# A change to a kernel

A Trainium2 kernel in Tile. Each change is traced through the code before it is run; then its result is given, and at the end why.

## The inputs

From the reference program:

~~~python
kernel_name = 'mk_macaron_d2_jaxref_r4_a1a2ec'
~~~

The reference program's inputs, by name, type and shape:

~~~text
L0_attn_x: float32 [8, 512, 256]
L0_attn_Wv: float32 [256, 256]
L0_attn_Wk: float32 [256, 256]
L0_attn_bk: float32 [256]
L0_attn_Wq: float32 [256, 256]
L0_attn_bq: float32 [256]
L0_attn_Wo: float32 [256, 256]
L0_ffn_w_gate: float32 [704, 256]
L0_ffn_w_up: float32 [704, 256]
L0_ffn_w_down: float32 [256, 704]
L1_attn_wq: float32 [256, 256]
L1_attn_aq: float32 [16, 256]
L1_attn_bq: float32 [256, 16]
L1_attn_wk: float32 [256, 256]
L1_attn_ak: float32 [16, 256]
L1_attn_bk: float32 [256, 16]
L1_attn_wv: float32 [256, 256]
L1_attn_av: float32 [16, 256]
L1_attn_bv: float32 [256, 16]
L1_attn_wo: float32 [256, 256]
L1_attn_ao: float32 [16, 256]
L1_attn_bo: float32 [256, 16]
L1_ffn_gamma_x: float32 [256]
L1_ffn_gamma_slot: float32 [256]
L1_ffn_slot_embeds: float32 [8, 128, 256]
L1_ffn_w1: float32 [256, 1024]
L1_ffn_w2: float32 [1024, 256]
~~~

## The kernel

This version passes the check below. Parts that the changes do not touch are left out, as marked.

~~~python
from contextlib import ExitStack
import numpy as np
import concourse.bacc as bacc
import concourse.bass as bass
import concourse.tile as tile
from concourse import mybir
from concourse._compat import with_exitstack
from concourse.bass_utils import run_bass_kernel_spmd
from concourse.masks import make_identity
FP = mybir.dt.float32
BF = mybir.dt.bfloat16
I32 = mybir.dt.int32
AF = mybir.ActivationFunctionType
ALU = mybir.AluOpType
AX = mybir.AxisListType
PSUM = bass.MemoryType.PSUM
P = 128
D = 256
KD = D // P
S = 512
NT = S // P
FF = 704
FH = FF // 2
NFC = (FF + P - 1) // P
HEADS = 16
HD = D // HEADS
HPT = P // HD
RANK = 16
SLOTS = 1024
NS = SLOTS // P
HID = 1024
NH = HID // P
DECAY = 0.99
LN_EPS = 1e-5
NORM_EPS = 1e-12
QBLK = 16
SHRINK = 1.0 - 2.0**-22
FLOOR = 1.2 * 2.0**22
STEEP = (2.0**22 / 5.7) ** 0.5
WIDE = 5
NARROW = 6
XBUFS = 4
HIDS = 2
SLACK = 0.3
SHARE = {"front": 1.0, "back": 0.9, "experts": 1.15}
BEHIND = 60.0
AFTER = 40.0
class Meter:
    LOADS = {AF.Exp: "exp", AF.Gelu: "gelu", AF.Silu: "silu", AF.Sigmoid: "sigmoid"}
    HOP = 0.12
    BYTES, LANDS = 220e3, 1.4
    RUN = 0.0036
    STRETCH = 3.413
    HOLE = 0.3
    def __init__(self, nc):
        self._nc = nc
        self.at = dict.fromkeys(("PE", "DVE", "ACT", "POOL", "SP"), 0.0)
        self._written, self._used = {}, {}
        self._table, self._mode = None, None
        self.end, self.last = 0.0, None
        self.moved = 0.0
        self.far = set()
        self.stretch, self.worked, self.full = self.STRETCH, 0.0, False
        self.banks = set()
        self.holds = {"DVE": [], "POOL": []}
        self.kept, self.fill = None, None
        self.tensor = _Engine(self, "PE", nc.tensor)
        self.vector = _Engine(self, "DVE", nc.vector)
        self.scalar = _Engine(self, "ACT", nc.scalar)
        self.gpsimd = _Engine(self, "POOL", nc.gpsimd)
        self.sync = _Engine(self, "SP", nc.sync)
    def used(self, t):
        return self._used.get(t.tensor.name, 0.0)
    def not_before(self, t, at):
        for k in self._pieces(t):
            self._used[k] = (None, at)
    def _pieces(self, x):
        if x.tensor.name in self.far:
            return [(x.tensor.name, 0)]
        pitch, free = x.ap[0][0], x.ap[1:]
        first = x.offset % pitch if pitch else x.offset
        last = first + sum(s * (n - 1) for s, n in free)
        return [(x.tensor.name, k) for k in range(first // 512, last // 512 + 1)]
    def begins(self, engine, aps):
        at = self.at[engine]
        for x in aps:
            if x is aps[0] and x.tensor.name in self.far:
                continue
            for k in self._pieces(x):
                who, t = self._written.get(k, (engine, 0.0))
                at = max(at, t if who == engine else t + self.HOP)
        for k in self._pieces(aps[0]) if aps[0].tensor.name not in self.far else ():
            who, t = self._used.get(k, (engine, 0.0))
            at = max(at, t if who == engine else t + self.HOP)
        return at
    def emit(self, engine, op, call, args, kwargs):
        aps = [x for x in (*args, *kwargs.values()) if isinstance(x, bass.AP)]
        if engine == "DVE" and self.fill:
            while self.begins(engine, aps) > self.at[engine] + self.HOLE and self.fill():
                pass
        at, cost = self.begins(engine, aps), self.cost(engine, op, args, kwargs, aps)
        if self.shares(engine, op, aps):
            other = self.holds["POOL" if engine == "DVE" else "DVE"]
            for a, b in sorted(other):
                if a < at + cost and at < b:
                    at = b
            other[:] = [x for x in other if x[1] > at - 20.0]
            self.holds[engine].append((at, at + cost))
        cost *= self.slow(at, cost) if engine == "PE" else 1.0
        at += cost
        self.at[engine] = self.end = at
# ... lines 112 to 124 left out
    def shares(self, engine, op, aps):
        if engine == "DVE":
            ins = sum(x.tensor.name not in self.banks for x in aps[1:])
            return ins > 1 or (op == "tensor_scalar" and self.banks.isdisjoint(x.tensor.name for x in aps))
        return engine == "POOL" and len(aps) > 1
    def slow(self, at, cost):
        while at >= self.stretch:
            if self.worked < 0.05 * self.STRETCH:
                self.full = False
            elif self.worked > 0.9 * self.STRETCH:
                self.full = True
            self.stretch, self.worked = self.stretch + self.STRETCH, 0.0
        times = 1.0 if self.full else 2.0
        self.worked += cost * times
        return times
    def flush(self):
        kept, self.kept = self.kept, None
        for x in kept or ():
            self.emit(*x)
    def cost(self, engine, op, args, kwargs, aps):
# ... lines 145 to 162 left out
        if engine == "ACT":
            func = self.LOADS.get(args[2] if op == "activation" else None)
            swap = 1.3 if func and func != self._table else 0.0
            self._table = func or self._table
            return swap + 0.17 + 0.85 * n
        if engine == "DVE":
            if op == "reciprocal":
                return 0.19 + 6.3 * n
            if op == "tensor_scalar" and "accum_out" not in kwargs and self.banks.isdisjoint(x.tensor.name for x in aps):
                return 0.19 + 0.53 * n
            return 0.19 + 1.04 * n
        return (1.0 if ALU.pow in (*args, *kwargs.values()) else 0.4) + 2.1 * n
class _Engine:
    def __init__(self, meter, name, engine):
        self._meter, self._name, self._engine = meter, name, engine
    def __getattr__(self, op):
        call = getattr(self._engine, op)
        def emit(*args, **kwargs):
            m = self._meter
            if self._name == "PE" and m.kept:
                m.flush()
                m.kept = []
            if self._name != "PE" and m.kept is not None:
                m.kept.append((self._name, op, call, args, kwargs))
            else:
                m.emit(self._name, op, call, args, kwargs)
        return emit
class Lane:
    def __init__(self, name):
        self.name = name
        self.units = []
        self.gen = None
        self.banks, self.needs, self.token = "", (), False
        self.later = []
        self.spent = 0.0
        self.places = [0, 1]
        self.slabs, self.narrow, self.held = None, NARROW, None
class Chain:
    def __init__(self, steps, needs=(), places=None, first=False):
        self.steps, self.needs, self.places = list(steps), needs, places
        self.place = None
        self.ready = 0.0
        self.first = first
@with_exitstack
def macaron(ctx: ExitStack, tc: tile.TileContext, a: dict, out: bass.AP):
    nc = Meter(tc.nc)
    B = out.shape[0]
    const = ctx.enter_context(tc.tile_pool(name="const", bufs=1))
    xres = ctx.enter_context(tc.tile_pool(name="xres", bufs=1))
    small = ctx.enter_context(tc.tile_pool(name="small", bufs=6))
    psum = ctx.enter_context(tc.tile_pool(name="psum", bufs=1, space=PSUM))
    slab = ctx.enter_context(tc.tile_pool(name="slab", bufs=1))
    dram = ctx.enter_context(tc.tile_pool(name="dram", bufs=1, space=bass.MemoryType.DRAM))
    ctx.enter_context(tc.manual_schedule())
    W = D + 1
    free = {"p": [(0.0, k) for k in range(3)], "o": [(0.0, k) for k in range(2)]}
    taken, kept = [], {}
    def take(kind, name, shape, keep=False):
        at, slot = free[kind].pop(0)
        t = psum.tile(shape, FP, tag=f"{kind}{slot}", name=name, bufs=1)
        nc.not_before(t, at)
        nc.banks.add(t.tensor.name)
        if keep:
            kept[name] = kind, slot, t
        else:
            taken.append((kind, slot, t))
        return t
    def pair(name):
        return take("p", name, [P, 2, 512])
    def one(name, keep=False):
        return take("o", name, [P, 512], keep)
    def drop(name):
        taken.append(kept.pop(name))
    def settle():
        for kind, slot, t in taken:
            free[kind].append((nc.used(t), slot))
            free[kind].sort()
        taken.clear()
    def wide(lane, name, *shape):
        return shaped(lane.slabs.tile([P, 1104], FP, tag=f"wide_{lane.name}", name=name, bufs=WIDE), shape)
    def narrow(lane, name, *shape):
        return shaped(lane.slabs.tile([P, 512], FP, tag=f"narrow_{lane.name}", name=name, bufs=lane.narrow), shape)
    def shaped(t, shape):
        n = int(np.prod(shape))
        if len(shape) == 1:
            return t[:, :n]
        if len(shape) == 2:
            return t[:, :n].rearrange("p (a b) -> p a b", b=shape[1])
        return t[:, :n].rearrange("p (a b c) -> p a b c", b=shape[1], c=shape[2])
    xs = {}
    def load_x(b):
        xs[b] = xres.tile([P, NT, D], FP, tag="x", name=f"x{b}", bufs=XBUFS)
        nc.sync.dma_start(out=xs[b], in_=a["L0_attn_x"][b].rearrange("(c p) d -> p c d", p=P))
    def store_x(b):
        nc.sync.dma_start(out=out[b].rearrange("(c p) d -> p c d", p=P), in_=xs.pop(b))
    def weight(name, shape, src, pool=const):
        t = pool.tile(shape, FP, tag=name, name=name)
        nc.sync.dma_start(out=t, in_=src)
        return t
    def rows(src):
        return src.rearrange("(c p) d -> p c d", p=P)
    ident = const.tile([P, P], FP, tag="ident", name="ident")
    make_identity(tc.nc, ident)
    identb = const.tile([P, P], BF, tag="identb", name="identb")
    nc.vector.tensor_copy(identb, ident)
    causalb = const.tile([P, 2, P], BF, tag="causalb", name="causalb")
    causalT = const.tile([P, P], FP, tag="causalT", name="causalT")
    for t, pattern, cm in ((causalb, [[0, 2], [-1, P]], 1), (causalT, [[1, P]], -1)):
        nc.gpsimd.memset(t, 0.0)
        nc.gpsimd.affine_select(
            out=t, in_=t, pattern=pattern, compare_op=ALU.is_ge, fill=-1e30, base=0, channel_multiplier=cm
        )
    neghalf = const.tile([P, NS], FP, tag="neghalf", name="neghalf")
    nc.gpsimd.memset(neghalf, -0.5)
    nmx = []
    for u in range(2):
        t = const.tile([P, NT, P], FP, tag=f"nmx{u}", name=f"nmx{u}")
        nc.gpsimd.memset(t, 0.0)
        nmx.append(t)
    def power(src, n, name):
        r = small.tile([P, NS], FP, tag="power", name=name)
        nc.gpsimd.tensor_tensor(out=r[:, :n], in0=src, in1=neghalf[:, :n], op=ALU.pow)
        return r[:, :n]
    ys, numbers = {}, []
    def normalise(lane, b, tiles, unit):
        mixes = unit == "dispatch"
        ys.setdefault(b, {})
        numbers.append(b)
        nm = f"{unit[:3]}_{b}_{len(numbers)}"
        if mixes and not ys[b]:
            ys[b]["all"] = wide(lane, f"y_{nm}", NT, W)
            nc.gpsimd.memset(ys[b]["all"][:, :, D:], 1.0)
        for t in tiles:
            if mixes:
                ys[b][t] = ys[b]["all"][:, t, :D]
            elif unit == "ffn":
                y = narrow(lane, f"y_{nm}_{t}", 2, D)
                ys[b][t], ys[b]["room", t] = y[:, 0, :], y[:, 1, :]
            elif t % 2 == 0:
                y = narrow(lane, f"y_{nm}_{t}", 2, D)
                ys[b][t], ys[b][t + 1] = y[:, 0, :], y[:, 1, :]
        n = len(tiles)
        st = small.tile([P, NT, 6], FP, tag="st", name=f"st_{nm}")
        mv = small.tile([P, NT, 2], FP, tag="mv", name=f"mv_{nm}")
        cs = small.tile([P, NT], FP, tag="cs", name=f"cs_{nm}")
        scale = []
        def moments():
            for k, t in enumerate(tiles):
                nc.vector.bn_stats(out=st[:, k, :], in_=xs[b][:, t, :])
                nc.vector.bn_aggr(out=mv[:, k, :], in_=st[:, k, :])
            nc.vector.tensor_scalar(cs[:, :n], mv[:, :n, 1], LN_EPS, None, ALU.add)
            scale.append(power(cs[:, :n], n, f"rstd_{nm}"))
        def norm():
            rstd = scale.pop()
            nsq = small.tile([P, NT], FP, tag="nsq", name=f"nsq_{nm}")[:, :n]
            nc.vector.tensor_tensor(nsq, rstd, rstd, ALU.mult)
            nc.vector.tensor_tensor(nsq, nsq, mv[:, :n, 1], ALU.mult)
            nc.vector.tensor_scalar(nsq, nsq, float(D), NORM_EPS**2, ALU.mult, ALU.max)
            rn = power(nsq, n, f"rn_{nm}")
            c = small.tile([P, NT], FP, tag="c", name=f"c_{nm}")[:, :n]
            nc.vector.scalar_tensor_tensor(c, rstd, float(D) ** 0.5, rn, ALU.mult, ALU.mult)
            scale.append(c)
        def rows_of_tile(k, t, y):
            nc.vector.tensor_scalar(
                y, xs[b][:, t, :], mv[:, k, 0:1], scale[0][:, k : k + 1], ALU.subtract, ALU.mult
            )
        steps = [(None, moments)] + [(None, norm)] * mixes
        for k, t in enumerate(tiles):
            ys[b].setdefault("tokens", []).append(("y", nm, t))
            steps.append((("y", nm, t), lambda k=k, t=t, y=ys[b][t]: rows_of_tile(k, t, y)))
        lane.later.append(Chain(steps))
    def enter(lane, b, unit):
        yield "", (), None
        for t in range(0, NT, 2):
            normalise(lane, b, (t, t + 1), unit)
    def columns(lane, src, name):
        ps = pair(f"tr_{name}")
        for c in range(NT):
            for d in range(KD):
                nc.tensor.transpose(ps[:, d, c * P : (c + 1) * P], src[c][:, d * P : (d + 1) * P], ident)
        dst = wide(lane, f"yT_{name}", KD, S)
        nc.scalar.copy(dst, ps)
        return dst
    def quantise_steps(v, room, n, name, tiles):
        v3 = v.rearrange("p (n k) -> p n k", k=QBLK)
        big = room.bitcast(BF)
        t = {}
        def largest():
            t["scale"], t["rec"] = tiles(n, name)
            nc.vector.tensor_reduce(t["scale"], v3, AX.X, ALU.max, apply_absolute_value=True)
        def scales():
            nc.vector.tensor_scalar(t["scale"], t["scale"], -1.0 / 6.0, -1e-12, ALU.mult, ALU.min)
            nc.vector.reciprocal(t["rec"], t["scale"])
            nc.vector.tensor_scalar(t["rec"], t["rec"], -SHRINK, None, ALU.mult)
        def times(kind):
            nc.vector.tensor_tensor(v3, v3, t[kind].unsqueeze(2).to_broadcast([P, n, QBLK]), ALU.mult)
        def rounded(op):
            nc.vector.scalar_tensor_tensor(v, big, FLOOR, v, ALU.add, op)
        return [
            largest,
            scales,
            lambda: times("rec"),
            lambda: nc.scalar.activation(big, v, AF.Square, scale=STEEP),
            lambda: rounded(ALU.add),
            lambda: rounded(ALU.subtract),
            lambda: times("scale"),
        ]
    def run(steps):
        for step in steps:
            step()
    BLK = 32
    NB = P // BLK
    def sent(step):
        step.sent = True
        return step
    def through_hbm(turn, dst, n, name):
        t = {}
        def away():
            turn()
            t["d"] = d = dram.tile([P, NB, n], FP, tag=f"d{n}", name=f"d_{name}", bufs=6)
            nc.far.add(d.tensor.name)
            z = dst().rearrange("p (b n) -> p b n", b=NB)
            to = d.rearrange("(b i) a n -> i b a n", b=NB)
            for k in range(NB):
                nc.sync.dma_start(out=to[:, :, k, :], in_=z[BLK * k : BLK * (k + 1)])
        def back():
            nc.sync.dma_start(out=dst(), in_=t["d"].rearrange("p a n -> p (a n)"))
        return [away, sent(back)]
    def blocks(dst, src):
        nc.vector.transpose(dst, src)
    few = const.tile([P, BLK], FP, tag="few", name="few")
    nc.gpsimd.memset(few, 0.0)
    def spread_later(lane, fill_few, n, rows, needs, token, name):
        t = {}
        def away():
            z = small.tile([P, BLK], FP, tag="z", name=f"z_{name}", bufs=2)
            fill_few()
            nc.vector.transpose(z, few)
            t["d"] = d = dram.tile([n, P], FP, tag=f"row{n}", name=f"row_{name}", bufs=6)
            nc.far.add(d.tensor.name)
            for k in range(NB):
                nc.sync.dma_start(out=d[:, BLK * k : BLK * (k + 1)], in_=z[BLK * k : BLK * k + n, :])
        def back():
            row = t["d"].rearrange("(o n) p -> o (n p)", o=1)
            nc.sync.dma_start(out=rows(), in_=row.to_broadcast([P, n * P]))
        lane.later.append(Chain([(None, away), (token, sent(back))], needs, first=True))
    def quantise_later(lane, v, room, n, name, token, needs=()):
        def tiles(n, name):
            return [
                lane.held.tile([P, n], FP, tag=f"{kind}{n}_{lane.name}_{chain.place}", name=f"{kind}_{name}", bufs=1)
                for kind in ("scale", "rec")
            ]
        steps = quantise_steps(v, room, n, name, tiles)
        chain = Chain([(None, step) for step in steps[:-1]] + [(token, steps[-1])], needs, lane.places)
        lane.later.append(chain)
    def project(dst, yT, w, o):
        for d in range(KD):
            nc.tensor.matmul(dst, w[:, d, o * P : (o + 1) * P], yT[:, d, :], start=(d == 0), stop=(d == KD - 1))
    def project_tokens(dst, yT, w, tiles=range(NT)):
        for t in tiles:
            for d in range(KD):
                nc.tensor.matmul(
                    dst[:, t // 2, (t % 2) * D : (t % 2 + 1) * D],
                    yT[:, d, t * P : (t + 1) * P],
                    w[:, d, :],
                    start=(d == 0),
                    stop=(d == KD - 1),
                )
    def tokens(ps):
        return ps.rearrange("p u (c d) -> p (u c) d", c=2)
    w_in = const.tile([P, KD, 2 * FF], FP, tag="w_in", name="w_in")
    w_dn = const.tile([P, NFC, D], FP, tag="w_dn", name="w_dn")
    seT = const.tile([P, KD, SLOTS], FP, tag="seT", name="seT")
    w1g = const.tile([P, KD, HID], FP, tag="w1g", name="w1g")
    Wvo = const.tile([P, KD, D], FP, tag="Wvo", name="Wvo")
    dec = const.tile([P, S], FP, tag="dec", name="dec")
    half = const.tile([P, 2], FP, tag="half", name="half")
    mark = const.tile([P, 2], FP, tag="mark", name="mark")
    unmark = const.tile([P, 2], FP, tag="unmark", name="unmark")
    lora = {n: const.tile([P, KD, D], FP, tag=f"eff{n}", name=f"eff{n}") for n in "qkvo"}
    wt = {}
    def ffn_weights(prep):
        nw = 2 * FF // P
        full, rest = FF // P, FF % P
        gu = prep.tile([P, nw, D], FP, tag="gu", name="gu")
# ... lines 448 to 454 left out
        def room_of(n, name):
            return prep.tile([P, NT * D // 2], FP, tag="e", name=f"e_{name}", bufs=2)[:, : n // 2]
        def in_prep(n, name):
            return [prep.tile([P, n], FP, tag=f"{kind}{n}", name=f"{kind}_{name}") for kind in ("scale", "rec")]
# ... lines 459 to 469 left out
    def other_weights(lane, prep):
        nc.gpsimd.memset(w_dn[FF % P :, NFC - 1, :], 0.0)
        dn = prep.tile([P, KD, FF], FP, tag="dn", name="dn")
        nc.sync.dma_start(out=dn, in_=rows(a["L0_ffn_w_down"]))
        for d in range(KD):
            e = prep.tile([P, FF // 2], FP, tag=f"e{d}", name=f"e_dn_{d}")
# ... lines 476 to 498 left out
        WvT = prep.tile([P, KD, D], FP, tag="WvT", name="WvT")
        ps = one("tr_wv")
# ... lines 501 to 506 left out
        decls = prep.tile([P, NT - 1], FP, tag="decls", name="decls")
# ... lines 508 to 514 left out
        ps = one("wvo")
# ... lines 516 to 551 left out
        gxs = prep.tile([P, KD], FP, tag="gxs", name="gxs")
# ... lines 553 to 555 left out
        ss = prep.tile([P, NS], FP, tag="ss", name="ss")
        sq = prep.tile([P, KD, D], FP, tag="WvT", name="sq")[:, 0, :]
# ... lines 558 to 575 left out
        nm = f"f{tag}_{b}"
        y = ys.pop(b)
        yTs, hs, hTs = {}, {}, {}
        def rows_quantised(t):
            needs = [k for k in y["tokens"] if k[2] == t]
            quantise_later(lane, y[t], y["room", t][:, : D // 2], D // QBLK, f"x_{nm}_{t}", ("x", nm, t), needs)
        def rows_turned(t):
            ps = one(f"tr_{nm}_{t}")
            for d in range(KD):
                nc.tensor.transpose(ps[:, d * P : (d + 1) * P], y[t][:, d * P : (d + 1) * P], ident)
            yTs[t] = y["room", t].rearrange("p (d t) -> p d t", d=KD)
            nc.scalar.copy(yTs[t], ps[:, : KD * P].rearrange("p (d t) -> p d t", d=KD))
# ... lines 588 to 606 left out
        def hidden_turned(t):
            h = hs.pop(t).rearrange("p u n -> p (u n)")
            ps = pair(f"hTp_{nm}_{t}")
            for f in range(NFC):
                nc.tensor.transpose(ps[:, f // 4, (f % 4) * P : (f % 4 + 1) * P], h[:, f * P : (f + 1) * P], ident)
            hTs[t] = hT = wide(lane, f"hT_{nm}_{t}", NFC, P)
            nc.scalar.copy(hT, ps.rearrange("p u (c t) -> p (u c) t", c=4)[:, :NFC, :])
        def down(t):
            hT = hTs.pop(t)
            ps = one(f"dn_{nm}_{t}")
            for f in range(NFC):
                nc.tensor.matmul(ps[:, :D], hT[:, f, :], w_dn[:, f, :], start=(f == 0), stop=(f == NFC - 1))
            xv = xs[b][:, t, :]
            nc.vector.scalar_tensor_tensor(xv, ps[:, :D], 0.5, xv, ALU.mult, ALU.add)
            if after:
                normalise(lane, b, (t,), after)
# ... lines 623 to 640 left out
        nm = f"r_{b}"
        y = ys.pop(b)
        yield "p", tuple(y["tokens"]), ("yT", nm)
        yT = columns(lane, y, nm)
# ... lines 645 to 654 left out
        ps = pair(f"v_{nm}")
# ... lines 656 to 696 left out
    NQ = 4
    QS = SLOTS // NQ
    begun, slotted, drained, mixed = [], set(), set(), set()
    held = {}
    def dispatch(lane, b, tag, ep):
        nm = f"m{tag}_{b}"
# ... lines 703 to 705 left out
        yT = columns(lane, y, nm)
        lg = ep[f"lg{begun.index((b, tag)) % 2}"].tile([P, NS, S], FP, tag="lg", name=f"lg_{nm}")
        smax = small.tile([P, NS], FP, tag="smax", name=f"smax_{nm}", bufs=2)
        sums = small.tile([P, NS], FP, tag="sums", name=f"sums_{nm}", bufs=2)
        most = small.tile([P, NT], FP, tag="most", name=f"most_{nm}", bufs=2)
        eds, later, rb = {}, {}, {}
        def weights(h):
            def one_tile(j):
                jj = j % NT
                if jj == 0:
                    for g in range(2):
                        eds[h, g] = wide(lane, f"ed_{nm}_{h}_{g}", 2 * S)
                e = narrow(lane, f"e_{nm}_{j}", S)
                nc.scalar.activation(
                    e, lg[:, j, :], AF.Exp, bias=smax[:, j : j + 1], accum_out=sums[:, j : j + 1]
                )
                later[j] = e
            def turn(j):
                e = later.pop(j)
                for g in range(2):
                    v = eds[h, g].rearrange("p (b i n j) -> p n i b j", b=NB, i=2, n=NT)
                    blocks(v[:, j % NT], e[:, g * 2 * P : (g + 1) * 2 * P].rearrange("p (i b t) -> p i b t", i=2, b=NB))
            steps = []
            for j in range(h * NT, (h + 1) * NT):
                steps += [(None, lambda j=j: one_tile(j)), (None, lambda j=j: turn(j))]
            ways = [through_hbm(lambda: None, lambda g=g: eds[h, g], 2 * NT * BLK, f"ed_{nm}_{h}_{g}") for g in range(2)]
            last = steps.pop()[1]
            def all_away():
                last()
                for w in ways:
                    w[0]()
            steps.append((("away", nm, h), all_away))
            needs = (("lt", nm, 2 * h), ("lt", nm, 2 * h + 1))
            lane.later.append(Chain(steps, needs, first=True))
            for g in range(2):
                lane.later.append(Chain([(("ed", nm, h, g), ways[g][1])], (("away", nm, h),)))
            def room():
                if h not in rb:
                    rb[h] = narrow(lane, f"rb_{nm}_{h}", S)
                return rb[h]
            def over():
                nc.vector.reciprocal(few[:, :NT], sums[:, h * NT : (h + 1) * NT])
            spread_later(lane, over, NT, room, (("away", nm, h),), ("rb", nm, h), f"rb_{nm}_{h}")
        for h in range(2):
            for g in (2 * h, 2 * h + 1):
                yield "p", (("yT", nm),), ("lt", nm, g)
                ps = pair(f"lt_{nm}_{g}")
                for c in range(2):
                    project(ps[:, c, :], yT, seT, 2 * g + c)
                for c in range(2):
                    j = 2 * g + c
# ... lines 757 to 764 left out
        def highest(j):
            if j == 1:
                top.append(narrow(lane, f"top_{nm}", S))
            nc.vector.tensor_tensor(top[0], lg[:, 0, :] if j == 1 else top[0], lg[:, j, :], ALU.max)
        lane.later.append(
            Chain(
                [(("top", nm) if j == NS - 1 else None, lambda j=j: highest(j)) for j in range(1, NS)],
                (("lt", nm, 1), ("lt", nm, 3)),
            )
        )
        yield "o", (("top", nm),), ("most", nm)
        ps = one(f"nm_{nm}")
        for i in range(NT):
            nc.tensor.transpose(ps[:, i * P : (i + 1) * P], top[0][:, i * P : (i + 1) * P], ident)
        nc.vector.tensor_reduce(
            most, ps.rearrange("p (i n) -> p i n", i=NT), AX.X, ALU.max, negate=True
        )
        tms = []
        def room_tm():
            if not tms:
                tms.append(narrow(lane, f"tm_{nm}", S))
            return tms[0]
        def mosts():
            nc.vector.tensor_copy(few[:, :NT], most)
        spread_later(lane, mosts, NT, room_tm, (("most", nm),), ("nm", nm), f"nm_{nm}")
        def less(j):
            hs = lg[:, j : j + 2, :]
            nc.vector.tensor_tensor(hs, hs, tms[0].unsqueeze(1).to_broadcast([P, 2, S]), ALU.add)
        def combine(j):
            hs = lg[:, j : j + 2, :]
            nc.scalar.activation(hs, hs, AF.Exp)
        lane.later.append(
            Chain(
                [(None, lambda j=j: less(j)) for j in range(0, NS, 2)]
                + [(("cw", nm) if j == NS - 2 else None, lambda j=j: combine(j)) for j in range(0, NS, 2)],
                (("nm", nm), ("away", nm, 0), ("away", nm, 1)),
            )
        )
        slTs = {}
        def slots(h, d):
            ps = one(f"sl_{nm}_{h}_{d}")
            for i in range(NT):
                nc.tensor.matmul(
                    ps,
                    y["all"][:, i, d * P : (d + 1) * P],
                    eds[h, i // 2].rearrange("p (a i n j) -> p i n a j", a=NB, i=2, n=NT)[:, i % 2],
                    start=(i == 0),
                    stop=(i == NT - 1),
                )
            if d == 0:
                slTs[h] = ep["slT"].tile([P, KD, S], FP, tag="slT", name=f"slT_{nm}_{h}", bufs=2)
            nc.vector.tensor_tensor(slTs[h][:, d, :], ps, rb[h], ALU.mult)
        while begun.index((b, tag)) and begun[begun.index((b, tag)) - 1] not in drained:
            yield None, (), None
        for h in range(2):
# ... lines 820 to 822 left out
        held[b, tag] = slTs, lg
        slotted.add((b, tag))
    def experts(lane, b, tag, ep):
        nm = f"e{tag}_{b}"
        slTs, lg = held.pop((b, tag))
        proc = ep["proc"].tile([P, NS, W], FP, tag="proc", name=f"proc_{nm}")
        nc.gpsimd.memset(proc[:, :, D:], 2.0)
        for q in range(NQ):
            hids = []
            for m in range(NH // 4):
                yield "p", tuple(("slT", b, tag, q // 2, d) for d in range(KD)), ("h", nm, q, m)
                ps = pair(f"h_{nm}_{q}_{m}")
                for c in range(4):
# ... lines 836 to 843 left out
                hid = ep["hid"].tile([P, 4, QS], FP, tag="hid", name=f"hid_{nm}_{q}_{m}", bufs=HIDS)
                nc.scalar.activation(hid, ps.rearrange("p u (c n) -> p (u c) n", c=2), AF.Gelu)
                hids.append(hid)
            if q == NQ - 1:
                drained.add((b, tag))
            yield "o", (("h", nm, q, 0), ("h", nm, q, 1)), ("p", nm, q)
            ps = one(f"p_{nm}_{q}")
            for n in range(NH):
                for c in range(2):
                    nc.tensor.matmul(
                        ps[:, c * D : (c + 1) * D],
                        hids[n // 4][:, n % 4, c * P : (c + 1) * P],
                        wt["2"][:, n, :],
                        start=(n == 0 and c == 0),
                        stop=(n == NH - 1 and c == 1),
                    )
            nc.scalar.copy(proc[:, 2 * q : 2 * q + 2, :D], ps.rearrange("p (c d) -> p c d", c=2))
        for i in range(NT):
            yield "o", tuple(("p", nm, q) for q in range(NQ)) + (("cw", f"m{tag}_{b}"),), None
            po = one(f"mo_{nm}_{i}")
            for j in range(NS):
                nc.tensor.matmul(
                    po[:, :W], lg[:, j, i * P : (i + 1) * P], proc[:, j, :], start=(j == 0), stop=(j == NS - 1)
                )
            rs = small.tile([P, 1], FP, tag="rsc", name=f"rs_{nm}_{i}")
            nc.vector.reciprocal(rs, po[:, D:W])
            xv = xs[b][:, i, :]
            nc.vector.scalar_tensor_tensor(xv, po[:, :D], rs, xv, ALU.mult, ALU.add)
        mixed.add((b, tag))
        if tag == 2:
            store_x(b)
    NG = HPT // 2
    VW = HD + 1
    def attention(lane, b, after):
        nm = f"a_{b}"
        y = ys.pop(b)
        va = wide(lane, f"va_{nm}", NT * HEADS * VW + 16)
        nc.gpsimd.memset(va, 1.0)
        yield "p", tuple(y["tokens"]), ("yT", nm)
        yT = columns(lane, y, nm)
        qv, kv = {}, {}
        def qk(o):
            ps = pair(f"qk_{nm}_{o}")
            project(ps[:, 0, :], yT, lora["q"], o)
            project(ps[:, 1, :], yT, lora["k"], o)
            for u in range(2):
                q_ = narrow(lane, f"qv_{nm}_{o}_{u}", S)
                k_ = narrow(lane, f"kv_{nm}_{o}_{u}", S)
                nc.scalar.activation(k_, ps[:, 1, :], AF.Identity, scale=unmark[:, u : u + 1], bias=mark[:, u : u + 1])
                nc.vector.tensor_scalar(q_, ps[:, 0, :], half[:, u : u + 1], None, ALU.mult)
                qv[2 * o + u], kv[2 * o + u] = q_, k_
        yield "p", (("yT", nm),), ("qk", nm, 0)
        qk(0)
        yield "p", (("yT", nm),), ("v", nm)
        ps = pair(f"v_{nm}")
        project_tokens(ps, yT, lora["v"])
        for u in range(2):
            for c in range(2):
                nc.scalar.copy(
                    va[:, (2 * u + c) * HEADS * VW : (2 * u + c + 1) * HEADS * VW].rearrange("p (h e) -> p h e", e=VW)[
                        :, :, :HD
                    ],
                    ps[:, u, c * D : (c + 1) * D].rearrange("p (h e) -> p h e", e=HD),
                )
        cx = wide(lane, f"cx_{nm}", NT, D)
        def rows_of(r):
            return slice(32 * r, 32 * (r + 1))
        by_query = (((0, 0), (2, P)), ((3, 0),), ((1, 0),))
        by_key = (((0, 0),), ((1, 0), (3, S - P)), ((2, 0),))
        NK = len(by_key)
        def four(name, lhs, rhs, parts, mask, between=lambda: None):
            ps = [pair(f"{name}_{g}") for g in range(2)]
            bank = [ps[r // 2][:, r % 2, :] for r in range(NG)]
            for k, (ls, rs, to, _) in enumerate(parts):
                for r in range(NG):
                    nc.tensor.matmul(
                        bank[r][:, to], lhs[rows_of(r), ls], rhs[rows_of(r), rs], start=(k == 0), stop=mask is None and k == len(parts) - 1
                    )
            between()
            if mask is None:
                return ps
            first, n = parts[0][3], len(parts)
            for r in range(NG):
                if n == 1:
                    at, m = bank[r][:, first : first + P], mask[:, 0, :]
                else:
                    step = (parts[1][3] - first) // P
                    at, m = bank[r].rearrange("p (c k) -> p c k", k=P)[:, first // P :: step, :], mask
                nc.tensor.matmul(at, identb, m, start=False, stop=True)
            return ps
        def masked(ps, starts, by):
            for c in starts:
                own = ps[:, :, c : c + P]
                nc.vector.tensor_tensor(own, own, by.unsqueeze(1).to_broadcast([P, 2, P]), ALU.add)
        def largest(n, k):
            u = n % 2
            parts = []
            for i, c in by_query[k]:
                w = (i + 1) * P
                parts.append((slice(i * P, w), slice(0, w), slice(c, c + w), c + w - P))
            ps = four(f"s_{nm}_{n}_{k}", qv[n], kv[n], parts, causalb)
            for g in range(2):
                for i, c in by_query[k]:
                    cols = nmx[u][:, i, :].rearrange("p (r f) -> p r f", f=32)
                    nc.vector.tensor_reduce(
                        cols[:, 2 * g : 2 * g + 2, HD * (1 - u)],
                        ps[g][:, :, c : c + (i + 1) * P],
                        AX.X,
                        ALU.max,
                        negate=True,
                    )
        def lower(n):
            ps = one(f"mx_{nm}_{n}")
            for i in range(NT):
                nc.tensor.transpose(ps[:, i * P : (i + 1) * P], nmx[n % 2][:, i, :], ident)
            nc.vector.tensor_tensor(qv[n], qv[n], ps, ALU.add)
        def weights(n, k, between=lambda: None):
            parts, end = [], 0
            for j, c in by_key[k]:
                end = c + S - j * P
                parts.append((slice(j * P, (j + 1) * P), slice(j * P, S), slice(c, end), c))
            return four(f"st_{nm}_{n}_{k}", kv[n], qv[n], parts, None, between), end
        def exponentials(n, k, ps, end):
            pT = []
            for g in range(2):
                t = wide(lane, f"pT_{nm}_{n}_{k}_{g}", 2, S)
                masked(ps[g], [c for _, c in by_key[k]], causalT)
                nc.scalar.activation(t[:, :, :end], ps[g][:, :, :end], AF.Exp)
                pT.append(t)
            return pT
        def values(n, k, pc, pT):
            o, u = divmod(n, 2)
            for j, c in by_key[k]:
                for r in range(NG):
                    at = (j * HEADS + o * HPT + 2 * r + u) * VW
                    nc.tensor.matmul(
                        pc[rows_of(r), j * P :],
                        va[:, at : at + 32],
                        pT[r // 2][:, r % 2, c : c + S - j * P],
                        start=(j == 0),
                        stop=(k == NK - 1),
                    )
        def tokens_again(n, ctxT):
            o, u = divmod(n, 2)
            ps = one(f"ct_{nm}_{n}")
            for i in range(NT):
                nc.tensor.transpose(ps[:, i * P : (i + 1) * P], ctxT[:, i * P : (i + 1) * P], ident)
            p4 = ps.rearrange("p (i r f) -> p i r f", i=NT, f=32)
            rs = small.tile([P, NT, NG], FP, tag="rs16", name=f"rs_{nm}_{n}")
            nc.vector.reciprocal(rs, p4[:, :, :, HD])
            for i in range(NT):
                nc.vector.tensor_tensor(
                    cx[:, i, o * P : (o + 1) * P].rearrange("p (r v e) -> p v r e", v=2, e=HD)[:, u],
                    p4[:, i, :, :HD],
                    rs[:, i, :].unsqueeze(2).to_broadcast([P, NG, HD]),
                    ALU.mult,
                )
        N = 2 * KD
        for k in range(NK):
            yield "pp", (("qk", nm, 0),), ("s", nm, 0, k)
            largest(0, k)
        yield "o", tuple(("s", nm, 0, k) for k in range(NK)), ("q", nm, 0)
        lower(0)
        ctxT = None
        for n in range(N):
            if ctxT is not None:
                yield "o", (("ctx", nm, n - 1),), ("cx", nm, n - 1)
                tokens_again(n - 1, ctxT)
            for k in range(NK):
                if k == 0:
                    yield "ppo", (("q", nm, n), ("v", nm)), ("st", nm, n, k)
                    ps, end = weights(n, k)
                    pc = one(f"c_{nm}_{n}", keep=True)
                else:
                    yield "pp", (("q", nm, n), ("st", nm, n, k - 1)), ("st", nm, n, k)
                    ps, end = weights(n, k, lambda: values(n, k - 1, pc, pT))
                pT = exponentials(n, k, ps, end)
                if n == 1 and k == 0:
                    yield "p", (("yT", nm),), ("qk", nm, 1)
                    qk(1)
                if n + 1 < N:
                    yield "pp", (("qk", nm, (n + 1) // 2),), ("s", nm, n + 1, k)
                    largest(n + 1, k)
            yield "", (("st", nm, n, NK - 1), ("v", nm)), ("ctx", nm, n)
            values(n, NK - 1, pc, pT)
            ctxT = narrow(lane, f"ctx_{nm}_{n}", S)
            nc.scalar.copy(ctxT, pc)
            drop(f"c_{nm}_{n}")
            if n + 1 < N:
                yield "o", tuple(("s", nm, n + 1, k) for k in range(NK)), ("q", nm, n + 1)
                lower(n + 1)
        yield "o", (("ctx", nm, N - 1),), ("cx", nm, N - 1)
        tokens_again(N - 1, ctxT)
        yield "p", tuple(("cx", nm, n) for n in range(N)), ("cxT", nm)
        cxT = columns(lane, [cx[:, t, :] for t in range(NT)], f"cx_{nm}")
        for g in range(NT // 2):
            yield "o", (("cxT", nm),), None
            ps = one(f"o_{nm}_{g}")
            for t in (2 * g, 2 * g + 1):
                for d in range(KD):
                    nc.tensor.matmul(
                        ps[:, (t % 2) * D : (t % 2 + 1) * D],
                        cxT[:, d, t * P : (t + 1) * P],
                        lora["o"][:, d, :],
                        start=(d == 0),
                        stop=(d == KD - 1),
                    )
            xv = xs[b][:, 2 * g : 2 * g + 2, :]
            nc.vector.tensor_tensor(xv, xv, ps.rearrange("p (c d) -> p c d", c=2), ALU.add)
            normalise(lane, b, (2 * g, 2 * g + 1), after)
    done = {}
    def go(lane, chain):
        if chain.places is not None and chain.place is None:
            chain.place = chain.places.pop(0)
        token, step = chain.steps.pop(0)
        step()
        chain.ready = nc.end + (nc.HOP if nc.last != "DVE" else 0.0)
        if token:
            done[token] = nc.end
        if not chain.steps:
            lane.later.remove(chain)
            if chain.places is not None:
                chain.places.append(chain.place)
    def is_sent(chain):
        return getattr(chain.steps[0][1], "sent", False)
    def since(chain):
        if any(t not in done for t in chain.needs):
            return None
        return max([chain.ready] + [done[t] for t in chain.needs])
    def put_off(by):
        found = []
        for lane in lanes:
            for chain in sorted(lane.later, key=lambda c: not c.first):
                free_place = chain.places is None or chain.place is not None or chain.places
                at = since(chain)
                if not is_sent(chain) and at is not None and at <= by and free_place:
                    found.append((lane, chain))
                    break
        return min(found, key=lambda x: (not x[1].first, x[0].spent), default=None)
    def to_send():
        found = [
            (since(chain), n, lane, chain)
            for n, lane in enumerate(lanes)
            for chain in lane.later
            if is_sent(chain) and since(chain) is not None
        ]
        return min(found, key=lambda x: x[:2], default=(float("inf"), 0, None, None))
    def fill():
        found = put_off(nc.at["DVE"])
        if found:
            nc.fill = None
            go(*found)
            nc.fill = fill
        return bool(found)
    def advance(lane):
        while True:
            if lane.gen is None:
                if not lane.units or not lane.units[0][0]():
                    return False
                lane.gen = lane.units.pop(0)[1](lane)
            if lane.token is not False:
                return True
            nxt = next(lane.gen, None)
            if nxt is None:
                lane.gen = None
                continue
            lane.banks, lane.needs, token = nxt
            if lane.banks is None:
                return False
            lane.token = token
            return True
    def begins(lane):
        at = 0.0
        for kind in "po":
# ... lines 1118 to 1120 left out
            if n:
                at = max(at, free[kind][n - 1][0])
        for t in lane.needs:
            if t not in done:
                return None
            at = max(at, done[t])
        return at + nc.HOP
    def emit(lane):
        busy = nc.at["PE"]
        token, lane.token = lane.token, False
        late, lane.later, nc.kept = lane.later, [], []
        nxt = next(lane.gen, None)
        late, lane.later = lane.later, late
        nc.fill = fill
        nc.flush()
        nc.fill = None
        lane.later += late
        if token:
            done[token] = nc.end
# ... lines 1140 to 1143 left out
        else:
            lane.banks, lane.needs, lane.token = nxt
            if lane.banks is None:
                lane.token = False
    def drive(until=lambda: False):
        while not until():
            live = [lane for lane in lanes if advance(lane)]
            if not live and not any(lane.later for lane in lanes):
                break
            least = min((lane.spent for lane in live), default=0.0)
# ... lines 1154 to 1168 left out
            if ready:
                emit(min(ready, key=lambda lane: lane.spent))
                continue
            first = min((when[lane.name] for lane in able), default=float("inf"))
            soonest = min(
                (since(c) for lane in lanes for c in lane.later if not is_sent(c) and since(c) is not None),
# ... lines 1175 to 1185 left out
    def always():
        return True
    def loading(b):
        def unit(lane):
            yield "", (), None
            load_x(b)
        return unit
    def front(b):
        return [
            (always, lambda lane: enter(lane, b, "ffn")),
            (always, lambda lane: ffn(lane, b, 0, "retention")),
            (always, lambda lane: retention(lane, b, "ffn")),
            (always, lambda lane: ffn(lane, b, 2, "dispatch")),
            (room_to_mix, lambda lane: dispatch(lane, b, 1, ep)),
        ]
    def back(b):
        return [
            (lambda: (b, 1) in mixed, lambda lane: enter(lane, b, "attention")),
            (always, lambda lane: attention(lane, b, "dispatch")),
            (room_to_mix, lambda lane: dispatch(lane, b, 2, ep)),
        ]
    def room_to_mix():
        return len(begun) < len(mixed) + 2 and f"lg{len(begun) % 2}" in ep
    ep = {}
    lanes = [Lane(name) for name in SHARE]
    for lane, b in zip(lanes, range(2)):
        lane.slabs, lane.held = slab, small
        lane.units = front(b)
    lanes[1].spent = BEHIND
    with tc.tile_pool(name="prep", bufs=1) as prep:
# ... lines 1216 to 1219 left out
    ep["lg0"] = ep["slT"] = ctx.enter_context(tc.tile_pool(name="mix", bufs=1))
    with tc.tile_pool(name="early", bufs=1) as early:
# ... lines 1222 to 1229 left out
    ep["lg1"] = ep["hid"] = ep["proc"] = ctx.enter_context(tc.tile_pool(name="experts", bufs=1))
# ... lines 1231 to 1242 left out
_TRANSPOSED = [f"L1_attn_{m}{n}" for m in "wb" for n in "qkvo"]
def _constants():
    t = np.arange(P, dtype=np.float64)
    ahead = t[None, :] - t[:, None]
    own = np.arange(P)[:, None] // HD == np.arange(HPT)[None, :]
    return {
        "decay_T": np.where(ahead >= 0, DECAY ** np.maximum(ahead, 0), 0.0),
        "decay_first": np.broadcast_to(DECAY**t, (P, P)),
        "decay_last": (DECAY ** (P - 1 - t) * DECAY)[:, None],
        "head_mask": np.where(own, HD**-0.5, 0.0),
    }
def kernel(**inputs):
# ... lines 1255 to 1261 left out
    args = {
        name: nc.dram_tensor(f"in_{name}", v.shape, mybir.dt.from_np(v.dtype), kind="ExternalInput").ap()
        for name, v in arrays.items()
    }
    out = nc.dram_tensor("out_0", inputs["L0_attn_x"].shape, FP, kind="ExternalOutput").ap()
# ... lines 1267 to 1271 left out
~~~

## The check

Each version is built for the chip and then run in the instruction-level simulator with its race detector on. The run must end, and the outputs must be finite and agree with the reference within bounds. A version can fail by a data race, a semaphore race, a deadlock, NaN or inf, wrong values, a read of memory that it has not written, or a refusal by the build. The simulator fills memory that was never written with NaN and refuses most reads of bytes that still belong to an earlier tile. Tile gives a tile its slot at its first write; tiles of one tag take their slots in the order in which the code first writes them, while other ready work may be reordered; a deadlock over slots is found when the kernel is built.

## Change 1, to the kernel above

~~~diff
--- before.py
+++ after.py
@@ -274,11 +274,6 @@
         )
     neghalf = const.tile([P, NS], FP, tag="neghalf", name="neghalf")
     nc.gpsimd.memset(neghalf, -0.5)
-    nmx = []
-    for u in range(2):
-        t = const.tile([P, NT, P], FP, tag=f"nmx{u}", name=f"nmx{u}")
-        nc.gpsimd.memset(t, 0.0)
-        nmx.append(t)
     def power(src, n, name):
         r = small.tile([P, NS], FP, tag="power", name=name)
         nc.gpsimd.tensor_tensor(out=r[:, :n], in0=src, in1=neghalf[:, :n], op=ALU.pow)
@@ -881,7 +876,7 @@
         nc.gpsimd.memset(va, 1.0)
         yield "p", tuple(y["tokens"]), ("yT", nm)
         yT = columns(lane, y, nm)
-        qv, kv = {}, {}
+        qv, kv, nmx = {}, {}, {}
         def qk(o):
             ps = pair(f"qk_{nm}_{o}")
             project(ps[:, 0, :], yT, lora["q"], o)
@@ -936,27 +931,38 @@
                 own = ps[:, :, c : c + P]
                 nc.vector.tensor_tensor(own, own, by.unsqueeze(1).to_broadcast([P, 2, P]), ALU.add)
         def largest(n, k):
-            u = n % 2
             parts = []
+            if k == 0:
+                nmx[n] = small.tile([P, BLK], FP, tag="nmx", name=f"nmx_{nm}_{n}")
+                nc.gpsimd.memset(nmx[n], 0.0)
             for i, c in by_query[k]:
                 w = (i + 1) * P
                 parts.append((slice(i * P, w), slice(0, w), slice(c, c + w), c + w - P))
             ps = four(f"s_{nm}_{n}_{k}", qv[n], kv[n], parts, causalb)
             for g in range(2):
                 for i, c in by_query[k]:
-                    cols = nmx[u][:, i, :].rearrange("p (r f) -> p r f", f=32)
                     nc.vector.tensor_reduce(
-                        cols[:, 2 * g : 2 * g + 2, HD * (1 - u)],
+                        nmx[n][:, : NG * NT].rearrange("p (r i) -> p r i", i=NT)[:, 2 * g : 2 * g + 2, i],
                         ps[g][:, :, c : c + (i + 1) * P],
                         AX.X,
                         ALU.max,
                         negate=True,
                     )
         def lower(n):
-            ps = one(f"mx_{nm}_{n}")
-            for i in range(NT):
-                nc.tensor.transpose(ps[:, i * P : (i + 1) * P], nmx[n % 2][:, i, :], ident)
-            nc.vector.tensor_tensor(qv[n], qv[n], ps, ALU.add)
+            t = {}
+            def away():
+                z = small.tile([P, BLK], FP, tag="z", name=f"z_mx_{nm}_{n}", bufs=2)
+                nc.vector.transpose(z, nmx.pop(n))
+                t["d"] = d = dram.tile([NG * NT, P], FP, tag="rows", name=f"mx_{nm}_{n}", bufs=6)
+                nc.far.add(d.tensor.name)
+                for k in range(NB):
+                    nc.sync.dma_start(out=d[:, BLK * k : BLK * (k + 1)], in_=z[BLK * k : BLK * k + NG * NT, :])
+            def back():
+                nc.sync.dma_start(
+                    out=qv[n][HD * (1 - n % 2) :: 32, :], in_=t["d"].rearrange("(r i) p -> r (i p)", i=NT)
+                )
+            needs = tuple(("s", nm, n, k) for k in range(NK))
+            lane.later.append(Chain([(None, away), (("q", nm, n), sent(back))], needs, first=True))
         def weights(n, k, between=lambda: None):
             parts, end = [], 0
             for j, c in by_key[k]:
@@ -1002,8 +1008,9 @@
         for k in range(NK):
             yield "pp", (("qk", nm, 0),), ("s", nm, 0, k)
             largest(0, k)
-        yield "o", tuple(("s", nm, 0, k) for k in range(NK)), ("q", nm, 0)
         lower(0)
+        yield "pp", (("qk", nm, 0),), ("s", nm, 1, 0)
+        largest(1, 0)
         ctxT = None
         for n in range(N):
             if ctxT is not None:
@@ -1018,20 +1025,20 @@
                     yield "pp", (("q", nm, n), ("st", nm, n, k - 1)), ("st", nm, n, k)
                     ps, end = weights(n, k, lambda: values(n, k - 1, pc, pT))
                 pT = exponentials(n, k, ps, end)
-                if n == 1 and k == 0:
+                if n == 0 and k == 1:
                     yield "p", (("yT", nm),), ("qk", nm, 1)
                     qk(1)
-                if n + 1 < N:
-                    yield "pp", (("qk", nm, (n + 1) // 2),), ("s", nm, n + 1, k)
-                    largest(n + 1, k)
+                m, l = n + 1 + (k + 1) // NK, (k + 1) % NK
+                if m < N:
+                    yield "pp", (("qk", nm, m // 2),), ("s", nm, m, l)
+                    largest(m, l)
+                    if l == NK - 1:
+                        lower(m)
             yield "", (("st", nm, n, NK - 1), ("v", nm)), ("ctx", nm, n)
             values(n, NK - 1, pc, pT)
             ctxT = narrow(lane, f"ctx_{nm}_{n}", S)
             nc.scalar.copy(ctxT, pc)
             drop(f"c_{nm}_{n}")
-            if n + 1 < N:
-                yield "o", tuple(("s", nm, n + 1, k) for k in range(NK)), ("q", nm, n + 1)
-                lower(n + 1)
         yield "o", (("ctx", nm, N - 1),), ("cx", nm, N - 1)
         tokens_again(N - 1, ctxT)
         yield "p", tuple(("cx", nm, n) for n in range(N)), ("cxT", nm)
~~~

### Trace

1. The diff, hunk by hunk.
 - Constants: the two zeroed `nmx{u}` tiles in `const`, [P, 4, 128], go.
 - `attention`: `nmx` becomes a local dict.
 - `largest`: a `small` tile [P, 32], tag "nmx", is zeroed at k == 0, and each reduce writes column r*4+i.
 - `lower`: the transpose in an "o" bank and the vector add go. A chain takes their place: `nc.vector.transpose` into a "z" tile, four DMAs to a DRAM tile "rows" [16, 128], and one DMA into four rows of `qv[n]`.
 - Prologue: the "o" yield before `lower(0)` goes, and `largest(1, 0)` is added.
 - Loop: `qk(1)` moves from n == 1, k == 0 to n == 0, k == 1; the `largest` calls run one step further ahead; `lower(m)` follows l == NK-1.
 - Loop end: the old `lower(n + 1)` yield goes.

2. Reduce output. `nmx[n][:, : NG * NT]` is [P, 16], viewed as r by i with i = 4; `[:, 2 * g : 2 * g + 2, i]` is [P, 2]. The input `ps[g][:, :, c : c + (i + 1) * P]` is [P, 2, w], so a reduction over X gives [P, 2]. `by_query` covers i = 0 and 2, then 3, then 1. All 16 columns are therefore written over three steps, and the memset fills columns 16 to 31, which the transpose reads. No column is read unwritten.

3. Is the layout right after the 32x32 block transposes? The Trainium skill's VectorE page states that the engine transposes independent 32x32 blocks. So z[32k + j, i'] = nmx[32k + i', j]. The DMA `d[:, BLK * k : BLK * (k + 1)]` from `z[BLK * k : BLK * k + NG * NT, :]` gives d[j, 32k + i'], i.e. row j = r*4+i over tokens p. `"(r i) p -> r (i p)"` gives [4, 512], head r by query token. That agrees with the old transposed columns.

4. Does overwriting replace the old add correctly? The target is `qv[n][HD * (1 - n % 2) :: 32, :]`. For n = 0 it is partitions 16, 48, 80, 112; for n = 1 it is 0, 32, 64, 96. The old columns `cols[..., HD * (1 - u)]` landed on those same partitions. The query is scaled by `half[:, u]`, whose fill is in lines left out; the name, and the pairing with `mark`/`unmark`, suggest zeros there. Dim 0 alone steps partitions, which is the legal form for a DMA. Values close on that reading.

5. Ordering of the chain. Its needs are the three tokens ("s", nm, n, k). `emit` sets `done[token]` after the flush, so all reduces are issued before `away`. `weights(n)` still needs ("q", nm, n), set when `back` is issued. Tile orders the transpose, the DRAM write and read, the row write after the score matmuls' reads, and the later reads. `m` and `n` are function arguments, so no closure drifts.

6. Loop trips. After the prologue `largest(0, 0..2)`, `lower(0)` and `largest(1, 0)` are done. n=0,k=0: m=1, l=1. n=0,k=1: m=1, l=2, then `lower(1)`. n=0,k=2: m=2, l=0. n=1,k=0: m=2, l=1. n=2,k=2: m=4, skipped. Every (m, l) up to (3, 2) occurs once. `largest(2, 0)` needs `qv[2]` at n=0,k=2, which explains the earlier `qk(1)`.

7. Small-tile slots. At most nmx[n+1] and nmx[n+2] are live per attention while head n runs, against six slots in `small`. "z" has the existing shape and two slots. SBUF shrinks by 4096 bytes per partition and grows by 6 x 128. Space closes.

8. Can the moved `qk(1)` find its narrow slots? `narrow` allocates tag `narrow_{lane.name}` with `bufs=lane.narrow`. `Lane` sets `self.narrow` to `NARROW = 6`, and the printed setup changes `lane.slabs` and `lane.held` but not `lane.narrow`. Each `qk(o)` makes four such tiles: `k_` and `q_` for u = 0 and 1.

9. The count in the passing version: two y tiles (two tokens each) and kv0, qv0, kv1, qv1 fill six. The y tiles die after `columns`. ctx_0 takes one of them. At n = 1, k = 0 `qk(1)` comes after `weights(1, 0)`: kv0 and qv0 have had their last read in `weights(0, 2)`, and ctx_0 its last in `tokens_again(0, ...)`. Free: kv0, qv0, ctx_0's slot and the other y slot, exactly four, with kv1 and qv1 live. It fits with nothing spare.

10. The count after the change: `qk(1)` runs at n == 0, k == 1, after `weights(0, 1)`. Still ahead in program order are `weights(0, 2)`, which reads `kv[0]` and `qv[0]`, and `weights(1, 0..2)` and `largest(1, 2)`, which read kv1 and qv1. Four slots are held, so two are free, the old y slots. First writes go kv2, qv2, kv3, qv3. kv2 and qv2 take the two; kv3 needs a slot while all six are held: kv0, qv0, kv1, qv1, kv2, qv2.

11. Could some release come first? kv2 and qv2 are first read by `largest(2, 0)`, emitted at n=0,k=2 or later. The earliest release among the six is kv0/qv0 by `weights(0, 2)` on TensorE. It is yielded after `qk(1)` and after `largest(1, 2)` in the same generator, so it is issued later.

12. Can TensorE reach `weights(0, 2)` while kv3 waits? ScalarE is held at `nc.scalar.activation(k_, ...)` for u = 1, and VectorE is held at the `q_` for u = 1, which needs the seventh or eighth slot. The kernel enters `tc.manual_schedule()`, so ScalarE and VectorE issue their instructions in the order written. The reduces of `largest(1, 2)` stand behind qv3 on VectorE, so its two pairs stay occupied, and the `qk` pair awaits its u = 1 readers. The kernel has three "p" slots, all held. `weights(0, 2)` takes two pairs, whose previous readers are those waiting instructions. A cycle closes: kv3 and qv3 wait for `weights(0, 2)`, which waits for banks whose readers follow them.

13. Could the count be larger than six? Lines 1216 to 1242 are partly left out and could set `lane.narrow`; eight would be needed. The printed lines give six, and the old placement fits six exactly.

14. Remaining place: wide slots. At n=0,k=1, yT, va, cx and two pT are live, five against `WIDE = 5`, as the old version had at n=1,k=0. This closes.

15. Weighing. Layout, tokens and the DRAM round trip hold up. The moved `qk(1)` asks for eight live tiles of a six-slot tag, with the freeing reads behind the blocked writes on every schedule. The forecast is a slot deadlock found at build, with an unseen enlargement of `lane.narrow` as the remaining doubt.

Verdict before the run: it deadlocks (chance of passing: 20 in 100).

### Result

The version deadlocked.

~~~text
DeadlockException: Deadlock detected!
Tile kv_a_0_1_1_3379 (needed by I-3396, InstActivation from kernel.py::124) is waiting for a slot of tag 'narrow_back' of pool 'slab' (bufs=6); all of that tag's slots are held by kv_a_0_0_0_3090, kv_a_0_0_1_3092, kv_a_0_1_0_3377, qv_a_0_0_0_3089, qv_a_0_0_1_3091, qv_a_0_1_0_3376.
If the tiles on a line above must be live at the same time, raise bufs= for their tag or give some of them another tag.
  line 1274, in kernel: with tile.TileContext(nc) as tc:
~~~

## Trying a fix

Steps 10 and 12 found this: `kv_a_0_1_1_3379` is kv3, I-3396 its activation, and the six holders in 'narrow_back' (bufs=6) are kv0 to kv2 and qv0 to qv2. `qk(1)` must follow `tokens_again(0, ...)`; straight after `weights(0, 2)` it would starve ctx_0.

~~~diff
--- before.py
+++ after.py
@@ -1026,9 +1026,11 @@
                     ps, end = weights(n, k, lambda: values(n, k - 1, pc, pT))
                 pT = exponentials(n, k, ps, end)
-                if n == 0 and k == 1:
+                if n == 1 and k == 0:
                     yield "p", (("yT", nm),), ("qk", nm, 1)
                     qk(1)
+                    yield "pp", (("qk", nm, 1),), ("s", nm, 2, 0)
+                    largest(2, 0)
                 m, l = n + 1 + (k + 1) // NK, (k + 1) % NK
-                if m < N:
+                if m < N and (m, l) != (2, 0):
                     yield "pp", (("qk", nm, m // 2),), ("s", nm, m, l)
                     largest(m, l)
~~~

At n == 1, k == 0 the slots of kv0, qv0, ctx_0 and the other y tile have had their last reads issued, so `qk(1)` gets its four beside kv1 and qv1. `largest(2, 0)` follows it, each other (m, l) still occurs once, and head 3 keeps its lead. Tile space is unchanged. The doubt left is a fault in the DRAM round trip that the deadlock hid, such as the row write into `qv[n]`; the layout argues against it. Chance of passing: 83 in 100.

The patched version passed the check.

The run confirms that `qk(1)` at n == 1, k == 0 cures the deadlock for the check, without a chip run. Of the change it gives up the earlier `qk(1)` and the extra lead of `largest(2, 0)`; the DRAM round trip and the other leads stay. The try's "must follow" is stricter than the rule: eight slots would fit at the change's own place, if SBUF has room, and with six, `qk(1)` between the copy into ctx_0 and `tokens_again(0, ...)` would leave only qv3 to wait, for transposes that do not read it (neither was run). That ctx_0 would starve was not run.

## Why change 1 failed

The rule, that tiles of one tag share `bufs` slots and that a slot comes free only after its tile's last access, here a read, comes from the code and the message. A first write is safe when the reads that free its slot do not stand behind it. Before the change the guard `n == 1 and k == 0` gave that order: the last reads of head 0's tiles and of ctx_0 had already been emitted.

On a chip. The build stops while the instructions are being ordered, so no program exists and nothing reaches a chip.

The trace in hindsight. Steps 10 to 12 decided the case, and their slot count holds. The result settles step 13's doubt about an unseen `lane.narrow`, since the message prints the slot count. Step 4 rested on the unprinted fill of `half`; the patched version keeps that overwrite of `qv[n]` and passes, so the check supports it. The bank cycle of step 12 is likely, as the message names only the slot tag. Step 14 counts one wide tile too many: `cx` is first written in `tokens_again(0, ...)`, so it holds no slot at n = 0, k = 1; that the wide tiles fit still holds. No second fault showed once `qk(1)` was moved.

To carry over. When a block that first-writes tiles of one tag is moved earlier, list the tiles of that tag whose last read now lies after it, add the new ones and compare with bufs. If the sum is larger, see whether the reads that would free a slot wait for the blocked writes, through data, an engine's order or other slots such as PSUM banks; if they do, it is a deadlock.
